# Graph attention, then GIN with MLPs, residuals and layer normalization

A Trainium2 kernel in raw Bass, and a series of changes to it. Each change is traced through the code, then its result is given.

The kernel runs eight chunks (`NC` = 8, four row tiles each) of masked graph attention, then eight chunks of GIN aggregation, small MLPs, a merge and a final normalization. The sync engine loads adjacency blocks into two `rows` slots. The vector engine thresholds and transposes them into the two halves of `maskT`. In the attention phase the scalar and vector engines write comparison steps into the four-slot `ring`, the tensor engine accumulates in `ps`, and gpsimd combines the copies in `sums`. In the GIN phase `gather` feeds `gin_layers` through `ps`, and `finish` normalizes each merged chunk in `res`, a view of `sums`, which gpsimd stores. Within the two phases the hand-overs are ordered by named semaphores whose awaited counts are linear in the chunk number `n`.

## The inputs

The reference program's inputs, by name, type and shape:

~~~text
x: float32 [4096, 128]
adj: float32 [4096, 4096]
L0_gnn_W: float32 [128, 128]
L0_gnn_a: float32 [4, 64]
L1_gnn_x2: float32 [4096, 128]
L1_gnn_eps1: float32 [1]
L1_gnn_eps2: float32 [1]
L1_gnn_W1: float32 [3, 128, 128]
L1_gnn_b1: float32 [3, 128]
L1_gnn_W2: float32 [3, 128, 128]
L1_gnn_b2: float32 [3, 128]
L1_gnn_Wm: float32 [128, 256]
L1_gnn_bm: float32 [128]
~~~

## The kernel

This version passes the check below.

~~~python
from contextlib import ExitStack
import concourse.bass as bass
from concourse import mybir
F32 = mybir.dt.float32
F16 = mybir.dt.float16
F8 = mybir.dt.float8e4
U8 = mybir.dt.uint8
I32 = mybir.dt.int32
ALU = mybir.AluOpType
ACT = mybir.ActivationFunctionType
X = mybir.AxisListType.X
RMAX = bass.bass_isa.ReduceOp.max
P = 128
Q = 32
NB = P // Q
K = 4
FP8_ONE = 56.0
STEP_GAIN = 2.0 ** 60
SPLIT = 2.0 ** 11
HP_TOP = 2.0 ** 13
Y_GAIN = 2.0 ** 10
RING = 4
ACT_STEPS = 10
SLOPE = 0.2
LN_EPS = 1e-5
def gat_gin_resnorm_kernel(nc, x, adj, w, a, x2, eps1, eps2, w1, b1, w2, b2, wm, bm, out):
    N, F = x.shape
    H, FH = a.shape[0], a.shape[1] // 2
    NT = N // P
    NC = NT // K
    CH = K * P
    JB = N // NB
    G = FH + 1
    HB = 4 * G
    ACC = H * HB + H * 2 * G
    BANK0 = 3 * HB
    L = w1.shape[0]
    with ExitStack() as ctx:
        def sb(name, shape, dt):
            return ctx.enter_context(nc.sbuf_tensor(name, shape, dt))
        def sem(name):
            return ctx.enter_context(nc.semaphore(name))
        s_dram = nc.dram_tensor("s_rows", [H, N], F32).ap()
        xs = sb("xs", [P, NT, F], F32)
        gat = sb("gat", [P, NT, F], F32)
        hv = sb("hv", [P, NT, H, HB], F16)
        rows = sb("rows", [P, 2, NB, JB], F32)
        mask = sb("mask", [P, 2, NB * JB], U8)
        maskT = sb("maskT", [P, 2, NC, CH], I32)
        ring = sb("ring", [P, RING, H, CH], I32)
        s_all = sb("s_all", [P, 2, H, CH], F32)
        sums = sb("sums", [P, K, ACC], F32)
        ident = sb("ident", [P, P], F32)
        wext = sb("wext", [P, F + 2 * H], F32)
        ds = sb("ds", [P, NT, 2 * H], F32)
        dneg = sb("dneg", [P, NT, H], F32)
        dbig = sb("dbig", [P, NT, H], F32)
        uw = sb("uw", [P, 2, NT, H], F32)
        top = sb("top", [P, H + 1], F32)
        topall = sb("topall", [P, H + 1], F32)
        hscale = sb("hscale", [P, 1], F32)
        rden = sb("rden", [P, K, H], F32)
        x2top = sb("x2top", [P, 4], F32)
        wt = sb("wt", [P, 2 * L + 2, P], F32)
        bias = sb("bias", [P, 2 * L], F32)
        bm_all = sb("bm_all", [P, F], F32)
        gain = sb("gain", [P, 2], F32)
        eps_all = sb("eps_all", [P, 2], F32)
        mean = sb("mean", [P, NT], F32)
        var = sb("var", [P, NT], F32)
        std = sb("std", [P, NT], F32)
        rstd = sb("rstd", [P, NT], F32)
        ps = ctx.enter_context(nc.psum_tensor("ps", [P, 8, 512], F32))
        flat_ring = ring[:].rearrange("p r h i -> p (r h i)").bitcast(F32)
        xT = flat_ring[:, 0:N]
        wraw = flat_ring[:, N:N + (2 * L + 2) * P].rearrange("p (l n) -> p l n", n=P)
        t_a = flat_ring[:, 0:NT * F].rearrange("p (t f) -> p t f", f=F)
        t_b = flat_ring[:, NT * F:2 * NT * F].rearrange("p (t f) -> p t f", f=F)
        s_rows = s_all[:].rearrange("p r h i -> p (r h i)")[0:H, :]
        flat_sums = sums[:].rearrange("p t n -> p (t n)")
        part = flat_sums[:, 0:2 * NT * G].rearrange("p (r t g) -> p r t g", r=2, g=G)
        a_all = flat_sums[:, 2 * NT * G:2 * NT * G + H * 2 * FH].rearrange("p (h f) -> p h f", h=H)
        vz = flat_sums[:, ACC * K - 2 * NT * H:ACC * K].rearrange("p (q t h) -> p q t h", q=2, h=H)
        yx = hv[:].rearrange("p t h n -> p (t h n)")[:, 0:4 * NT * F].rearrange(
            "p (q t f) -> p q t f", q=4, f=F)
        hid = s_all[:].rearrange("p r h i -> p (r h) i")
        res = flat_sums[:, 0:3 * K * F].rearrange("p (r k f) -> p r k f", r=3, f=F)
        ring8 = ring[:].rearrange("p r h i -> p (r h i)").bitcast(U8).rearrange(
            "p (r h i k) -> p r h i k", r=RING, h=H, k=K)
        ringf8 = ring[:].rearrange("p r h i -> p (r h i)").bitcast(F8).rearrange(
            "p (r h i k) -> p r h i k", r=RING, h=H, k=K)
        maskTf8 = maskT[:].rearrange("p r c i -> p (r c i)").bitcast(F8).rearrange(
            "p (r c i k) -> p r c i k", r=2, c=NC, k=K)
        x_v = x.rearrange("(b c w k) f -> b w c (k f)", b=NB, c=NC, w=Q)
        x2_v = x2.rearrange("(b c w k) f -> b w c (k f)", b=NB, c=NC, w=Q)
        out_v = out.rearrange("(b c w k) f -> c b w (k f)", b=NB, c=NC, w=Q)
        adj_v = adj.rearrange("(B c w k) (b j) -> c k b w B j", B=NB, c=NC, w=Q, b=NB)
        s_v = s_dram.rearrange("h (c i) -> c h i", i=CH)
        x_landed = sem("x_landed")
        w_landed = sem("w_landed")
        gin_w_landed = sem("gin_w_landed")
        x2_landed = sem("x2_landed")
        adj_landed = [sem(f"adj_landed{r}") for r in range(2)]
        s_stored = sem("s_stored")
        s_landed = [sem(f"s_landed{r}") for r in range(2)]
        out_stored = sem("out_stored")
        ident_zero = sem("ident_zero")
        ident_ready = sem("ident_ready")
        topall_ready = sem("topall_ready")
        wext_ready = sem("wext_ready")
        pe_pro = sem("pe_pro")
        act_pro = sem("act_pro")
        dve_pro = sem("dve_pro")
        chain = sem("chain")
        vz_ready = sem("vz_ready")
        uw_ready = sem("uw_ready")
        exp_ready = sem("exp_ready")
        part_ready = sem("part_ready")
        first_ready = sem("first_ready")
        rest_ready = sem("rest_ready")
        second_ready = sem("second_ready")
        masked = sem("masked")
        turned = sem("turned")
        act_steps = sem("act_steps")
        dve_steps = sem("dve_steps")
        b_ready = sem("b_ready")
        b_used = sem("b_used")
        acc_done = sem("acc_done")
        act_evac = sem("act_evac")
        dve_evac = sem("dve_evac")
        g_chain = sem("g_chain")
        den_ready = sem("den_ready")
        rden_ready = sem("rden_ready")
        combined = sem("combined")
        neg_ready = sem("neg_ready")
        elu_exp = sem("elu_exp")
        cent_ready = sem("cent_ready")
        sq_ready = sem("sq_ready")
        var_ready = sem("var_ready")
        std_ready = sem("std_ready")
        y_ready = sem("y_ready")
        y_first = sem("y_first")
        y_second = sem("y_second")
        x2_top = sem("x2_top")
        x2_topall = sem("x2_topall")
        x2_scale = sem("x2_scale")
        x2_first = sem("x2_first")
        x2_second = sem("x2_second")
        gin_done = sem("gin_done")
        hid_ready = sem("hid_ready")
        mlp_done = sem("mlp_done")
        merged = sem("merged")
        sum_ready = sem("sum_ready")
        o_sq = sem("o_sq")
        o_var = sem("o_var")
        o_std = sem("o_std")
        o_ready = sem("o_ready")
        passed = sem("passed")
        def wait(eng, s, value):
            if not isinstance(value, int) or value > 0:
                eng.wait_ge(s, value)
        def wait_apart(eng, counts):
            for q, v in counts:
                wait(eng, q, v)
            eng.sem_inc(passed, 1)
        def attention_chunks(eng, chunk):
            chunk(0, 0)
            chunk(1, 1)
            with eng.Fori(0, (NC - 2) // 2) as i:
                chunk(i * 2 + 2, 0)
                chunk(i * 2 + 3, 1)
        steps = [(k, h) for k in range(K) for h in range(H)]
        act_share, dve_share = steps[:ACT_STEPS], steps[ACT_STEPS:]
        block = ctx.enter_context(nc.Block())
        @block.sync
        def _(sp):
            sp.dma_start(wext[:, 0:F], w).then_inc(w_landed, 16)
            sp.dma_start(a_all, a.partition_broadcast(P)).then_inc(w_landed, 16)
            for b in range(NB):
                sp.dma_start(xs[b * Q:(b + 1) * Q, :, :].rearrange("p (c k) f -> p c (k f)", k=K),
                             x_v[b]).then_inc(x_landed, 16)
            def load_chunk(n, c):
                for t in range(K):
                    wait(sp, masked, n * K + t - 1)
                    for b in (0, 2, 1, 3):
                        sp.dma_start(rows[b * Q:(b + 1) * Q, t % 2, :, :],
                                     adj_v[c, t, b]).then_inc(adj_landed[t % 2], 16)
            for l in range(L):
                sp.dma_start(wraw[:, l, :], w1[l]).then_inc(gin_w_landed, 16)
                sp.dma_start(wraw[:, L + l, :], w2[l]).then_inc(gin_w_landed, 16)
            sp.dma_start(wraw[:, 2 * L:2 * L + 2, :],
                         wm.rearrange("o (q i) -> o q i", q=2)).then_inc(gin_w_landed, 16)
            with nc.allow_non_contiguous_dma("a bias per partition"):
                sp.dma_start(bias[:, 0:L], b1.rearrange("l f -> f l")).then_inc(gin_w_landed, 16)
                sp.dma_start(bias[:, L:2 * L], b2.rearrange("l f -> f l")).then_inc(gin_w_landed, 16)
            sp.dma_start(bm_all[:], bm.partition_broadcast(P)).then_inc(gin_w_landed, 16)
            sp.dma_start(eps_all[:, 0:1], eps1.partition_broadcast(P)).then_inc(gin_w_landed, 16)
            sp.dma_start(eps_all[:, 1:2], eps2.partition_broadcast(P)).then_inc(gin_w_landed, 16)
            load_chunk(0, 0)
            with sp.Fori(1, NC) as n:
                load_chunk(n, n)
            with sp.Fori(0, NC) as n:
                load_chunk(n + NC, n)
        @block.gpsimd
        def _(pool):
            pool.memset(ident[:], 0.0).then_inc(ident_zero, 1)
            pool.wait_ge(ident_zero, 1)
            pool.affine_select(out=ident[:], in_=ident[:], compare_op=ALU.not_equal, fill=1.0, base=0,
                               pattern=[[-1, P]], channel_multiplier=1).then_inc(ident_ready, 1)
            pool.wait_ge(dve_pro, NC + NC)
            pool.dma_start(s_dram, s_rows).then_inc(s_stored, 16)
            pool.wait_ge(dve_pro, NC + NC + 1)
            pool.partition_all_reduce(topall[:], top[:], P, RMAX).then_inc(topall_ready, 1)
            pool.wait_ge(s_stored, 16)
            for n in range(2):
                pool.dma_start(s_all[:, n, :, :], s_v[n].partition_broadcast(P)).then_inc(s_landed[n], 16)
            def load_s(n, par):
                pool.wait_ge(act_steps, (n - 1) * NC)
                pool.wait_ge(dve_steps, (n - 1) * NC)
                pool.dma_start(s_all[:, par, :, :],
                               s_v[n].partition_broadcast(P)).then_inc(s_landed[par], 16)
            def combine(n, last=False):
                o = sums[:].rearrange("p t n -> p t n")
                full = o[:, :, 0:H * HB].rearrange("p t (h q g) -> p t h q g", h=H, q=4)
                az = o[:, :, H * HB:ACC].rearrange("p t (h q g) -> p t h q g", h=H, q=2)
                base = n * 4
                pool.wait_ge(act_evac, n * K + K)
                pool.wait_ge(dve_evac, n * K + K)
                for t in range(K):
                    last = pool.tensor_tensor(full[:, t, :, 2:4, :], az[:, t, :, :, :],
                                              full[:, t, :, 2:4, :], ALU.subtract)
                last.then_inc(g_chain, 1)
                wait_apart(pool, [(g_chain, base + 1)])
                for t in range(K):
                    last = pool.tensor_scalar(full[:, t, :, 1:4:2, :], full[:, t, :, 1:4:2, :],
                                              1.0 / SPLIT, None, ALU.mult)
                last.then_inc(g_chain, 1)
                pool.wait_ge(g_chain, base + 2)
                for t in range(K):
                    last = pool.tensor_tensor(full[:, t, :, 0:4:2, :], full[:, t, :, 0:4:2, :],
                                              full[:, t, :, 1:4:2, :], ALU.add)
                last.then_inc(g_chain, 1)
                pool.wait_ge(g_chain, base + 3)
                for q in range(2):
                    last = pool.tensor_tensor(
                        full[:, :, :, 2 * q, :], full[:, :, :, 2 * q, :],
                        uw[:, q, bass.ds(n * K, K), :].unsqueeze(3).to_broadcast([P, K, H, G]), ALU.mult)
                last.then_inc(g_chain, 1)
                pool.wait_ge(g_chain, base + 4)
                pool.tensor_tensor(full[:, :, :, 0, :], full[:, :, :, 0, :], full[:, :, :, 2, :],
                                   ALU.add).then_inc(den_ready, 1)
                pool.wait_ge(den_ready, n + 1)
                pool.wait_ge(rden_ready, n + 1)
                pool.tensor_tensor(
                    gat[:, bass.ds(n * K, K), :].rearrange("p t (h g) -> p t h g", h=H),
                    full[:, :, :, 0, 0:FH],
                    rden[:].unsqueeze(3).to_broadcast([P, K, H, FH]), ALU.mult).then_inc(combined, 1)
            pool.wait_ge(uw_ready, 2)
            combine(0)
            load_s(2, 0)
            combine(1)
            load_s(3, 1)
            with pool.Fori(0, (NC - 4) // 2) as i:
                combine(i * 2 + 2)
                load_s(i * 2 + 4, 0)
                combine(i * 2 + 3)
                load_s(i * 2 + 5, 1)
            combine(NC - 2)
            combine(NC - 1)
            pool.wait_ge(b_used, NC * NC)
            for b in range(NB):
                pool.dma_start(t_b[b * Q:(b + 1) * Q, :, :].rearrange("p (c k) f -> p c (k f)", k=K),
                               x2_v[b]).then_inc(x2_landed, 16)
            pool.wait_ge(x2_top, 1)
            pool.partition_all_reduce(x2top[:, 1:2], x2top[:, 0:1], P, RMAX).then_inc(x2_topall, 1)
            with pool.Fori(0, NC) as n:
                pool.wait_ge(o_ready, n + 1)
                for b in range(NB):
                    pool.dma_start(out_v[n, b],
                                   res[b * Q:(b + 1) * Q, 2, :, :].rearrange("p k f -> p (k f)")
                                   ).then_inc(out_stored, 16)
                pool.wait_ge(out_stored, (n + 1) * 16 * NB)
        @block.tensor
        def _(pe):
            pe.wait_ge(ident_ready, 1)
            pe.wait_ge(x_landed, 16 * NB)
            for g in range(NC):
                for k in range(K):
                    last = pe.transpose(ps[:, g, k * P:(k + 1) * P], xs[:, g * K + k, :], ident[:])
                last.then_inc(pe_pro, 1)
            pe.wait_ge(wext_ready, 1)
            for g in range(NC):
                pe.wait_ge(act_pro, g + 1)
                if g >= 4:
                    pe.wait_ge(act_pro, NC + g - 4 + 1)
                    pe.wait_ge(dve_pro, g - 4 + 1)
                if g == 0:
                    pe.wait_ge(act_pro, NC)
                for half in range(2):
                    bank = 2 * (g % 4) + half
                    for k in range(2):
                        t = g * K + 2 * half + k
                        last = pe.matmul(ps[:, bank, k * 256:k * 256 + F + 2 * H], xT[:, t * P:(t + 1) * P],
                                         wext[:], start=(k == 0), stop=(k == 1), skip_group_check=True)
                last.then_inc(pe_pro, 1)
            pe.wait_ge(act_pro, 2 * NC)
            pe.wait_ge(dve_pro, NC)
            for g in range(NC):
                pe.matmul(ps[0:H, g, :], wext[:, F + H:F + 2 * H], xT[:, g * CH:(g + 1) * CH],
                          start=True, stop=True).then_inc(pe_pro, 1)
            pe.wait_ge(gin_w_landed, 16 * (2 * L + 6))
            pe.wait_ge(dve_pro, 2 * NC)
            for j in range(2 * L + 2):
                last = pe.transpose(ps[:, j // 4, (j % 4) * P:(j % 4 + 1) * P], wraw[:, j, :], ident[:])
            last.then_inc(pe_pro, 1)
            pe.wait_ge(second_ready, 2 * H)
            pe.wait_ge(act_pro, 2 * NC + 1)
            def attend(n, par):
                for c in range(NC):
                    m = n * NC + c
                    wait_apart(pe, [(b_ready, m + 1)])
                    for t in range(K):
                        if c == 0:
                            wait_apart(pe, [(act_evac, n * K + (t + 1 - K)),
                                            (dve_evac, n * K + (t + 1 - K))])
                        for k in range(K):
                            cols = slice(t * P, (t + 1) * P)
                            for h in range(H):
                                bank, at = (2 * t, h * HB) if h < 3 else (2 * t + 1, 0)
                                mm = pe.matmul(ps[:, bank, at:at + HB], ringf8[:, c % RING, h, cols, k],
                                               hv[:, c * K + k, h, :],
                                               start=(c == 0 and k == 0 and h in (0, 3)),
                                               stop=(c == NC - 1 and k == K - 1), skip_group_check=True)
                            if t == K - 1 and k == K - 1:
                                mm.then_inc(b_used, 1)
                            mm = pe.matmul(ps[:, 2 * t + 1, HB:HB + H * 2 * G], maskTf8[:, par, c, cols, k],
                                           hv[:, c * K + k, :, 2 * G:4 * G],
                                           start=False, stop=(c == NC - 1 and k == K - 1),
                                           skip_group_check=True)
                        if c == NC - 1:
                            mm.then_inc(acc_done, 1)
            attention_chunks(pe, attend)
            def layers(n):
                def layer(l):
                    for q in range(2):
                        pe.wait_ge(hid_ready, n * (2 * L + 2) + 2 * l + q + 1)
                        pe.matmul(ps[:, 4 + q, :], wt[:, q * L + l, :], hid[:, 2 * q + l % 2, :],
                                  start=True, stop=True).then_inc(mlp_done, 1)
                def merge():
                    pe.wait_ge(hid_ready, n * (2 * L + 2) + 2 * L + 2)
                    wait(pe, sum_ready, n)
                    for k in range(K):
                        for q in range(2):
                            mm = pe.matmul(ps[:, 6, k * F:(k + 1) * F],
                                           hid[:, 2 * q + L % 2, k * P:(k + 1) * P], wt[:, 2 * L + q, :],
                                           start=(k == 0 and q == 0), stop=(q == 1), skip_group_check=True)
                    mm.then_inc(merged, 1)
                return [lambda l=l: layer(l) for l in range(L)] + [merge]
            def gather(n, par, before):
                work = layers(before) if before is not None else []
                wait_apart(pe, [(turned, n * K + (NC * K + K))])
                for c in range(NC):
                    if c == 0:
                        wait_apart(pe, [(hid_ready, n * (2 * L + 2) + (2 - 2 * (2 * L + 2)))])
                    for k in range(K):
                        for q in range(4):
                            mm = pe.matmul(ps[:, 2 * par + q // 2, :], yx[:, q, c * K + k, :],
                                           maskTf8[:, par, c, :, k],
                                           start=(c == 0 and k == 0 and q % 2 == 0),
                                           stop=(c == NC - 1 and k == K - 1 and q % 2 == 1))
                    if c == NC - 1:
                        mm.then_inc(gin_done, 1)
                    if work and c % 2 == 1:
                        work.pop(0)()
            pe.wait_ge(y_second, 1)
            pe.wait_ge(x2_second, 1)
            pe.wait_ge(act_evac, NC * K)
            pe.wait_ge(dve_evac, NC * K)
            gather(0, 0, None)
            gather(1, 1, 0)
            with pe.Fori(0, (NC - 2) // 2) as i:
                gather(i * 2 + 2, 0, i * 2 + 1)
                gather(i * 2 + 3, 1, i * 2 + 2)
            for step in layers(NC - 1):
                step()
        @block.scalar
        def _(act):
            for g in range(NC):
                act.wait_ge(pe_pro, g + 1)
                act.activation(xT[:, g * CH:(g + 1) * CH], ps[:, g, :], ACT.Copy).then_inc(act_pro, 1)
            for g in range(NC):
                act.wait_ge(pe_pro, NC + g + 1)
                for half in range(2):
                    t = g * K + 2 * half
                    last = act.activation(
                        gat[:, t:t + 2, :],
                        ps[:, 2 * (g % 4) + half, :].rearrange("p (k n) -> p k n", k=2)[:, :, 0:F], ACT.Copy)
                last.then_inc(act_pro, 1)
            act.wait_ge(exp_ready, 1)
            act.activation(vz[:, 0], ds[:, :, 0:H], ACT.Exp).then_inc(vz_ready, 1)
            act.activation(vz[:, 1], ds[:, :, 0:H], ACT.Exp, scale=SLOPE).then_inc(vz_ready, 1)
            act.wait_ge(exp_ready, 3)
            act.activation(uw[:, 0], uw[:, 0], ACT.Exp).then_inc(uw_ready, 1)
            act.activation(uw[:, 1], uw[:, 1], ACT.Exp, scale=-1.0).then_inc(uw_ready, 1)
            for j in range(2 * H):
                h, q = j // 2, j % 2
                act.wait_ge(part_ready, j + 1)
                act.activation(hv[:, :, h, 2 * q * G:(2 * q + 1) * G], part[:, j % 2],
                               ACT.Copy).then_inc(first_ready, 1)
                act.wait_ge(rest_ready, j + 1)
                act.activation(hv[:, :, h, (2 * q + 1) * G:(2 * q + 2) * G], part[:, j % 2],
                               ACT.Copy, scale=SPLIT).then_inc(second_ready, 1)
            act.wait_ge(pe_pro, 3 * NC + 1)
            act.activation(wt[:].rearrange("p l n -> p (l n)"),
                           ps[:, 0:2, :].rearrange("p b n -> p (b n)"), ACT.Copy).then_inc(act_pro, 1)
            act.wait_ge(act_pro, 2 * NC + 1)
            def evacuate(n):
                wait(act, combined, n)
                for t in range(K):
                    act.wait_ge(acc_done, n * K + (t + 1))
                    act.activation(sums[:, t, 0:BANK0], ps[:, 2 * t, 0:BANK0],
                                   ACT.Copy).then_inc(act_evac, 1)
            def compare(n, par):
                for c in range(NC):
                    m = n * NC + c
                    counts = [(b_used, m + (1 - RING))]
                    if c == 0:
                        counts.append((s_landed[par], (n + (2 - par)) * 8))
                    wait_apart(act, counts)
                    for k, h in act_share:
                        last = act.activation(ringf8[:, c % RING, h, :, k], s_all[:, par, h, :],
                                              ACT.Sigmoid, bias=dbig[:, c * K + k, h:h + 1],
                                              scale=STEP_GAIN, saturate=False)
                    last.then_inc(act_steps, 1)
                    if c == 1 and not (isinstance(n, int) and n == 0):
                        evacuate(n - 1)
            attention_chunks(act, compare)
            evacuate(NC - 1)
            act.wait_ge(neg_ready, 1)
            act.activation(t_a, t_a, ACT.Exp).then_inc(elu_exp, 1)
            act.wait_ge(x2_scale, 1)
            act.activation(yx[:, 2], t_b, ACT.Copy, scale=x2top[:, 2:3]).then_inc(x2_first, 1)
            act.wait_ge(cent_ready, 1)
            act.activation(t_a, xs[:], ACT.Square).then_inc(sq_ready, 1)
            act.wait_ge(var_ready, 1)
            act.activation(std[:], var[:], ACT.Sqrt).then_inc(std_ready, 1)
            act.wait_ge(y_ready, 1)
            act.activation(yx[:, 0], xs[:], ACT.Copy, scale=Y_GAIN).then_inc(y_first, 1)
            def gin_layers(n, par):
                base = n * (2 * L + 2)
                act.wait_ge(gin_done, n + 1)
                for q in range(2):
                    wait(act, merged, n)
                    act.activation(hid[:, 2 * q, :], ps[:, 2 * par + q, :], ACT.Copy,
                                   scale=gain[:, q:q + 1]).then_inc(hid_ready, 1)
                for l in range(L):
                    for q in range(2):
                        act.wait_ge(mlp_done, n * 2 * L + 2 * l + q + 1)
                        act.activation(hid[:, 2 * q + (l + 1) % 2, :], ps[:, 4 + q, :], ACT.Relu,
                                       bias=bias[:, q * L + l:q * L + l + 1]).then_inc(hid_ready, 1)
                act.wait_ge(o_var, n + 1)
                act.activation(std[:, 0:K], var[:, 0:K], ACT.Sqrt).then_inc(o_std, 1)
            gin_layers(0, 0)
            gin_layers(1, 1)
            with act.Fori(0, (NC - 2) // 2) as i:
                gin_layers(i * 2 + 2, 0)
                gin_layers(i * 2 + 3, 1)
        @block.vector
        def _(dve):
            links = [0]
            def link(ins):
                links[0] += 1
                ins.then_inc(chain, 1)
                dve.wait_ge(chain, links[0])
            dve.wait_ge(w_landed, 32)
            wv = wext[:, 0:F].rearrange("p (h f) -> p h f", h=H)
            for q, at in ((1, F), (0, F + H)):
                link(dve.tensor_tensor(part[:, 0, 0:H, 0:FH], wv, a_all[:, :, q * FH:(q + 1) * FH], ALU.mult))
                last = dve.tensor_reduce(wext[:, at:at + H], part[:, 0, 0:H, 0:FH], X, ALU.add)
                if q == 1:
                    link(last)
            last.then_inc(wext_ready, 1)
            for g in range(NC):
                dve.wait_ge(act_pro, NC + g + 1)
                for half in range(2):
                    t = g * K + 2 * half
                    last = dve.tensor_copy(
                        ds[:, t:t + 2, :],
                        ps[:, 2 * (g % 4) + half, :].rearrange("p (k n) -> p k n", k=2)[:, :, F:F + 2 * H])
                last.then_inc(dve_pro, 1)
            for g in range(NC):
                dve.wait_ge(pe_pro, 2 * NC + g + 1)
                dve.tensor_copy(s_rows[:, g * CH:(g + 1) * CH], ps[0:H, g, :]).then_inc(dve_pro, 1)
            dve.wait_ge(dve_pro, NC)
            dve.wait_ge(act_pro, 2 * NC)
            dve.tensor_reduce(top[:, 0:H], ds[:, :, 0:H].rearrange("p t h -> p h t"), X, ALU.max)
            dve.tensor_scalar(dneg[:], ds[:, :, 0:H], -1.0, None, ALU.mult)
            link(dve.tensor_scalar(dbig[:], ds[:, :, 0:H], STEP_GAIN, None, ALU.mult))
            dve.tensor_reduce(top[:, H:H + 1], gat[:].rearrange("p t f -> p (t f)"), X, ALU.max,
                              apply_absolute_value=True).then_inc(dve_pro, 1)
            dve.wait_ge(topall_ready, 1)
            dall = topall[:, 0:H].unsqueeze(1).to_broadcast([P, NT, H])
            link(dve.tensor_tensor(ds[:, :, H:2 * H], ds[:, :, H:2 * H], dall, ALU.add))
            dve.tensor_tensor(ds[:, :, 0:H], ds[:, :, 0:H], dall, ALU.subtract).then_inc(exp_ready, 1)
            dve.tensor_scalar(uw[:, 0], ds[:, :, H:2 * H], 1.0 - SLOPE, 0.0, ALU.mult,
                              ALU.min).then_inc(exp_ready, 1)
            dve.tensor_scalar(uw[:, 1], ds[:, :, H:2 * H], 1.0 - SLOPE, 0.0, ALU.mult,
                              ALU.max).then_inc(exp_ready, 1)
            link(dve.tensor_scalar(topall[:, H:H + 1], topall[:, H:H + 1], 1e-30, None, ALU.max))
            link(dve.reciprocal(hscale[:], topall[:, H:H + 1]))
            link(dve.tensor_scalar(gat[:], gat[:], hscale[:, 0:1], None, ALU.mult))
            dve.wait_ge(vz_ready, 2)
            link(dve.tensor_scalar(vz.rearrange("p q t h -> p (q t h)"),
                                   vz.rearrange("p q t h -> p (q t h)"), HP_TOP, None, ALU.mult))
            for j in range(2 * H):
                h, q = j // 2, j % 2
                wait(dve, second_ready, j - 1)
                dve.tensor_copy(part[:, j % 2, :, FH], vz[:, q, :, h])
                dve.tensor_tensor(part[:, j % 2, :, 0:FH], gat[:, :, h * FH:(h + 1) * FH],
                                  vz[:, q, :, h:h + 1].to_broadcast([P, NT, FH]),
                                  ALU.mult).then_inc(part_ready, 1)
                dve.wait_ge(part_ready, j + 1)
                dve.wait_ge(first_ready, j + 1)
                dve.tensor_tensor(part[:, j % 2], part[:, j % 2], hv[:, :, h, 2 * q * G:(2 * q + 1) * G],
                                  ALU.subtract).then_inc(rest_ready, 1)
            def turn(n, par, t):
                s = n * K + t
                dve.wait_ge(adj_landed[t % 2], (n * 2 + (t // 2 + 1)) * 16 * NB)
                wait(dve, turned, s - 1)
                dve.tensor_scalar(mask[:, t % 2, :], rows[:, t % 2, :, :].rearrange("p b j -> p (b j)"),
                                  0.0, FP8_ONE, ALU.is_gt, ALU.mult).then_inc(masked, 1)
                dve.wait_ge(masked, s + 1)
                dve.transpose(
                    maskT[:, par, :, t * P:(t + 1) * P].rearrange("p c (b i) -> p b c i", b=NB),
                    mask[:, t % 2, :].bitcast(I32).rearrange("p (b c w) -> p b c w", b=NB, w=Q)
                ).then_inc(turned, 1)
            for t in range(K):
                turn(0, 0, t)
            def evacuate(n):
                wait(dve, combined, n)
                for t in range(K):
                    dve.wait_ge(acc_done, n * K + (t + 1))
                    dve.tensor_copy(sums[:, t, BANK0:ACC], ps[:, 2 * t + 1, 0:ACC - BANK0]).then_inc(dve_evac, 1)
            def reciprocals(n):
                dve.wait_ge(den_ready, n + 1)
                dve.reciprocal(rden[:], sums[:, :, 0:H * HB].rearrange("p t (h n) -> p t h n", h=H)[:, :, :, FH]
                               ).then_inc(rden_ready, 1)
            def mask_group(n, par, c):
                m = n * NC + c
                dve.wait_ge(act_steps, m + 1)
                dve.wait_ge(dve_steps, m + 1)
                dve.tensor_tensor(ring[:, c % RING], ring[:, c % RING],
                                  maskT[:, par, c:c + 1, :].to_broadcast([P, H, CH]),
                                  ALU.bitwise_and).then_inc(b_ready, 1)
            def compare(n, par):
                first = isinstance(n, int) and n == 0
                for c in range(NC):
                    m = n * NC + c
                    wait(dve, b_used, m + (1 - RING))
                    if c == 0:
                        dve.wait_ge(s_landed[par], (n + (2 - par)) * 8)
                        dve.wait_ge(turned, n * K + K)
                    for k, h in dve_share:
                        last = dve.tensor_scalar(ring8[:, c % RING, h, :, k], s_all[:, par, h, :],
                                                 dneg[:, c * K + k, h:h + 1], FP8_ONE, ALU.is_gt, ALU.mult)
                    last.then_inc(dve_steps, 1)
                    if c > 0:
                        mask_group(n, par, c - 1)
                    if c == 1 and not first:
                        evacuate(n - 1)
                    if c == 4 and not first:
                        reciprocals(n - 1)
                    if c % 2 == 1:
                        if c == 1:
                            wait(dve, acc_done, n * K)
                        turn(n + 1, 1 - par, c // 2)
                mask_group(n, par, NC - 1)
            dve.wait_ge(act_pro, 2 * NC + 1)
            attention_chunks(dve, compare)
            evacuate(NC - 1)
            reciprocals(NC - 1)
            am = topall[:, H:H + 1]
            dve.wait_ge(combined, NC)
            dve.wait_ge(b_used, NC * NC)
            dve.tensor_scalar(t_a, gat[:], am, 0.0, ALU.mult, ALU.min).then_inc(neg_ready, 1)
            link(dve.tensor_scalar(gat[:], gat[:], am, 0.0, ALU.mult, ALU.max))
            link(dve.tensor_tensor(xs[:], xs[:], gat[:], ALU.add))
            dve.wait_ge(x2_landed, 16 * NB)
            dve.tensor_reduce(x2top[:, 0:1], t_b.rearrange("p t f -> p (t f)"), X, ALU.max,
                              apply_absolute_value=True).then_inc(x2_top, 1)
            dve.wait_ge(elu_exp, 1)
            link(dve.scalar_tensor_tensor(out=xs[:], in0=t_a, scalar=-1.0, in1=xs[:],
                                          op0=ALU.add, op1=ALU.add))
            dve.wait_ge(x2_topall, 1)
            link(dve.tensor_scalar(x2top[:, 1:2], x2top[:, 1:2], 1e-30, None, ALU.max))
            link(dve.tensor_scalar(x2top[:, 3:4], x2top[:, 1:2], 1.0 / HP_TOP, None, ALU.mult))
            dve.reciprocal(x2top[:, 2:3], x2top[:, 3:4]).then_inc(x2_scale, 1)
            link(dve.tensor_reduce(mean[:], xs[:], X, ALU.add))
            link(dve.tensor_scalar(mean[:], mean[:], 1.0 / F, None, ALU.mult))
            dve.tensor_tensor(xs[:], xs[:], mean[:].unsqueeze(2).to_broadcast([P, NT, F]),
                              ALU.subtract).then_inc(cent_ready, 1)
            dve.wait_ge(x2_first, 1)
            dve.scalar_tensor_tensor(out=yx[:, 3], in0=t_b, scalar=x2top[:, 2:3], in1=yx[:, 2],
                                     op0=ALU.mult, op1=ALU.subtract).then_inc(x2_second, 1)
            dve.wait_ge(sq_ready, 1)
            link(dve.tensor_reduce(var[:], t_a, X, ALU.add))
            dve.tensor_scalar(var[:], var[:], 1.0 / F, LN_EPS, ALU.mult, ALU.add).then_inc(var_ready, 1)
            dve.wait_ge(std_ready, 1)
            link(dve.reciprocal(rstd[:], std[:]))
            dve.tensor_tensor(xs[:], xs[:], rstd[:].unsqueeze(2).to_broadcast([P, NT, F]),
                              ALU.mult).then_inc(y_ready, 1)
            dve.wait_ge(gin_w_landed, 16 * (2 * L + 6))
            dve.tensor_scalar(gain[:, 0:1], eps_all[:, 0:1], 2.0, 1.0 / Y_GAIN, ALU.add, ALU.mult)
            dve.tensor_scalar(gain[:, 1:2], eps_all[:, 1:2], 2.0, x2top[:, 3:4], ALU.add, ALU.mult)
            dve.wait_ge(y_ready, 1)
            dve.wait_ge(y_first, 1)
            dve.scalar_tensor_tensor(out=yx[:, 1], in0=xs[:], scalar=Y_GAIN, in1=yx[:, 0],
                                     op0=ALU.mult, op1=ALU.subtract).then_inc(y_second, 1)
            link(dve.tensor_tensor(xs[:], xs[:], bm_all[:].unsqueeze(1).to_broadcast([P, NT, F]), ALU.add))
            def finish(n):
                cen, sq, o = res[:, 0], res[:, 1], res[:, 2]
                at = n * 5
                base = links[0]
                wait(dve, o_ready, n)
                dve.wait_ge(merged, n + 1)
                dve.tensor_tensor(cen, ps[:, 6, :].rearrange("p (k f) -> p k f", k=K),
                                  xs[:, bass.ds(n * K, K), :], ALU.add).then_inc(sum_ready, 1)
                dve.wait_ge(sum_ready, n + 1)
                dve.tensor_reduce(mean[:, 0:K], cen, X, ALU.add).then_inc(chain, 1)
                dve.wait_ge(chain, at + (base + 1))
                dve.tensor_scalar(mean[:, 0:K], mean[:, 0:K], 1.0 / F, None, ALU.mult).then_inc(chain, 1)
                dve.wait_ge(chain, at + (base + 2))
                dve.tensor_tensor(cen, cen, mean[:, 0:K].unsqueeze(2).to_broadcast([P, K, F]),
                                  ALU.subtract).then_inc(chain, 1)
                dve.wait_ge(chain, at + (base + 3))
                dve.tensor_tensor(sq, cen, cen, ALU.mult).then_inc(chain, 1)
                dve.wait_ge(chain, at + (base + 4))
                dve.tensor_reduce(var[:, 0:K], sq, X, ALU.add).then_inc(o_sq, 1)
                dve.wait_ge(o_sq, n + 1)
                dve.tensor_scalar(var[:, 0:K], var[:, 0:K], 1.0 / F, LN_EPS, ALU.mult,
                                  ALU.add).then_inc(o_var, 1)
                dve.wait_ge(o_std, n + 1)
                dve.reciprocal(rstd[:, 0:K], std[:, 0:K]).then_inc(chain, 1)
                dve.wait_ge(chain, at + (base + 5))
                wait(dve, out_stored, n * (16 * NB))
                dve.tensor_tensor(o, cen, rstd[:, 0:K].unsqueeze(2).to_broadcast([P, K, F]),
                                  ALU.mult).then_inc(o_ready, 1)
            def gin_chunk(n, par):
                wait(dve, gin_done, n)
                if not (isinstance(n, int) and n == NC - 1):
                    for t in range(K):
                        turn(n + (NC + 1), 1 - par, t)
                if not (isinstance(n, int) and n == 0):
                    finish(n - 1)
            gin_chunk(0, 0)
            gin_chunk(1, 1)
            with dve.Fori(0, (NC - 4) // 2) as i:
                gin_chunk(i * 2 + 2, 0)
                gin_chunk(i * 2 + 3, 1)
            gin_chunk(NC - 2, 0)
            gin_chunk(NC - 1, 1)
            finish(NC - 1)
_INS = ['x', 'adj', 'L0_gnn_W', 'L0_gnn_a', 'L1_gnn_x2', 'L1_gnn_eps1', 'L1_gnn_eps2', 'L1_gnn_W1',
        'L1_gnn_b1', 'L1_gnn_W2', 'L1_gnn_b2', 'L1_gnn_Wm', 'L1_gnn_bm']
_OUTS = [((4096, 128), 'float32')]
def kernel(**inputs):
    import numpy as _np
    import concourse.bacc as _bacc
    from concourse import mybir as _mybir
    from concourse.bass_utils import run_bass_kernel_spmd as _run
    nc = _bacc.Bacc("TRN2", target_bir_lowering=False, num_devices=1)
    arrays, args = {}, []
    for name in _INS:
        a = _np.ascontiguousarray(inputs[name])
        arrays[f"in_{name}_dram"] = a
        args.append(nc.dram_tensor(f"in_{name}_dram", a.shape, _mybir.dt.from_np(a.dtype), kind="ExternalInput").ap())
    for i, (shape, dtype) in enumerate(_OUTS):
        dt = _mybir.dt.from_np(_np.dtype(dtype))
        args.append(nc.dram_tensor(f"out_{i}_dram", shape, dt, kind="ExternalOutput").ap())
    gat_gin_resnorm_kernel(nc, *args)
    r = _run(nc, [arrays], core_ids=[0])
    got = tuple(r.results[0][f"out_{i}_dram"] for i in range(len(_OUTS)))
    return got[0]
~~~

## The check

Each version is built for the chip and then run in the instruction-level simulator with its race detector on. The run must end, and the outputs must be finite and agree with the reference within bounds. A version can fail by a data race (a PSUM bank conflict among them), a semaphore race, a deadlock, NaN or inf, wrong values, a read of memory that it has not written, or a refusal by the build. The simulator fills memory that was never written with NaN and refuses most reads of bytes that still belong to an earlier tile.

## Change 1, to the kernel above

~~~diff
--- before.py
+++ after.py
@@ -460,11 +460,9 @@
                                        bias=bias[:, q * L + l:q * L + l + 1]).then_inc(hid_ready, 1)
                 act.wait_ge(o_var, n + 1)
                 act.activation(std[:, 0:K], var[:, 0:K], ACT.Sqrt).then_inc(o_std, 1)
-            gin_layers(0, 0)
-            gin_layers(1, 1)
-            with act.Fori(0, (NC - 2) // 2) as i:
-                gin_layers(i * 2 + 2, 0)
-                gin_layers(i * 2 + 3, 1)
+            with act.Fori(0, NC // 2) as i:
+                gin_layers(i * 2, 0)
+                gin_layers(i * 2 + 1, 1)
         @block.vector
         def _(dve):
             links = [0]
~~~

The scalar engine's two peeled `gin_layers` calls and its loop over the remaining chunks become one `Fori` over all `NC // 2` pairs. Two things are to be checked: whether the `merged` wait that `gin_layers` now emits for the first chunk is satisfied before any merge has run, and whether `par` still selects the `ps` banks that `gather` filled for each chunk.

`wait` drops a wait only when `value` is an integer not above 0. With `n` now `i * 2`, the first trip emits `merged >= 0`, which a counter standing at 0 already meets. Each merge raises `merged` by one, so chunks 1 to 7 wait for 1 to 7, the same counts as before. Chunk 0 therefore needs no merge ahead of it, and no circle forms.

`act.Fori(0, NC // 2)` makes four trips and issues chunks 0 to 7 once each, even chunks with `par` 0 and odd chunks with `par` 1. On the tensor engine `gather(0, 0, None)`, `gather(1, 1, 0)` and the loop pairs follow the same parity. `gather` writes banks `2 * par + q // 2`, so 0 and 1 or 2 and 3, and raises `gin_done` once, on its last aggregation matmul.

`gin_layers` waits for `gin_done` at `n + 1` and reads `ps[:, 2 * par + q, :]`, the same two banks. Its `mlp_done` and `o_var` counts are linear in `n` and take the same values, and each call still raises `hid_ready` eight times.

Verdict: it passes the check.

Result: the version passed the check.

## Change 2, on top of change 1

~~~diff
--- before.py
+++ after.py
@@ -165,10 +165,10 @@
             eng.sem_inc(passed, 1)
         def attention_chunks(eng, chunk):
             chunk(0, 0)
-            chunk(1, 1)
             with eng.Fori(0, (NC - 2) // 2) as i:
+                chunk(i * 2 + 1, 1)
                 chunk(i * 2 + 2, 0)
-                chunk(i * 2 + 3, 1)
+            chunk(NC - 1, 1)
         steps = [(k, h) for k in range(K) for h in range(H)]
         act_share, dve_share = steps[:ACT_STEPS], steps[ACT_STEPS:]
         block = ctx.enter_context(nc.Block())
@@ -182,7 +182,7 @@
             def load_chunk(n, c):
                 for t in range(K):
                     wait(sp, masked, n * K + t - 1)
-                    for b in (0, 2, 1, 3):
+                    for b in range(NB):
                         sp.dma_start(rows[b * Q:(b + 1) * Q, t % 2, :, :],
                                      adj_v[c, t, b]).then_inc(adj_landed[t % 2], 16)
             for l in range(L):
@@ -256,15 +256,11 @@
                     full[:, :, :, 0, 0:FH],
                     rden[:].unsqueeze(3).to_broadcast([P, K, H, FH]), ALU.mult).then_inc(combined, 1)
             pool.wait_ge(uw_ready, 2)
-            combine(0)
-            load_s(2, 0)
-            combine(1)
-            load_s(3, 1)
-            with pool.Fori(0, (NC - 4) // 2) as i:
-                combine(i * 2 + 2)
-                load_s(i * 2 + 4, 0)
-                combine(i * 2 + 3)
-                load_s(i * 2 + 5, 1)
+            with pool.Fori(0, (NC - 2) // 2) as i:
+                combine(i * 2)
+                load_s(i * 2 + 2, 0)
+                combine(i * 2 + 1)
+                load_s(i * 2 + 3, 1)
             combine(NC - 2)
             combine(NC - 1)
             pool.wait_ge(b_used, NC * NC)
@@ -619,7 +615,6 @@
                 cen, sq, o = res[:, 0], res[:, 1], res[:, 2]
                 at = n * 5
                 base = links[0]
-                wait(dve, o_ready, n)
                 dve.wait_ge(merged, n + 1)
                 dve.tensor_tensor(cen, ps[:, 6, :].rearrange("p (k f) -> p k f", k=K),
                                   xs[:, bass.ds(n * K, K), :], ALU.add).then_inc(sum_ready, 1)
@@ -645,18 +640,15 @@
                                   ALU.mult).then_inc(o_ready, 1)
             def gin_chunk(n, par):
                 wait(dve, gin_done, n)
-                if not (isinstance(n, int) and n == NC - 1):
-                    for t in range(K):
-                        turn(n + (NC + 1), 1 - par, t)
+                for t in range(K):
+                    turn(n + (NC + 1), 1 - par, t)
                 if not (isinstance(n, int) and n == 0):
                     finish(n - 1)
             gin_chunk(0, 0)
-            gin_chunk(1, 1)
-            with dve.Fori(0, (NC - 4) // 2) as i:
+            with dve.Fori(0, (NC - 2) // 2) as i:
+                gin_chunk(i * 2 + 1, 1)
                 gin_chunk(i * 2 + 2, 0)
-                gin_chunk(i * 2 + 3, 1)
-            gin_chunk(NC - 2, 0)
-            gin_chunk(NC - 1, 1)
+            finish(NC - 2)
             finish(NC - 1)
 _INS = ['x', 'adj', 'L0_gnn_W', 'L0_gnn_a', 'L1_gnn_x2', 'L1_gnn_eps1', 'L1_gnn_eps2', 'L1_gnn_W1',
         'L1_gnn_b1', 'L1_gnn_W2', 'L1_gnn_b2', 'L1_gnn_Wm', 'L1_gnn_bm']
~~~

The attention, `combine` and `gin_chunk` loops are re-peeled, the `rows` loads go in plain order, `turn` becomes unconditional, and `finish` drops its `o_ready` wait. Two things are to be checked: whether `finish` can overwrite `cen` and `rstd` safely without that wait, and whether the re-peeled loops still issue every chunk once, with each `turn` matched by loads counted on `adj_landed`.

`finish` ends with a multiply into `o` that reads `cen` and `rstd` and raises only `o_ready`. The next `finish` starts by writing `cen`, which is `res[:, 0]` in `sums`. Within the loop four `turn` calls lie between them. Each waits for `masked` at `s + 1`, raised by an instruction behind that multiply in VectorE's strict FIFO. `rstd` is covered by the `sum_ready` wait.

After the loop, `finish(5)` is followed directly by `finish(NC - 2)`, whose only wait before writing `cen` is `merged >= 7`. That merge needs `sum_ready` at 6 and `hid_ready`, and the scalar engine behind it needs `o_var` at 6. All of these precede the multiply. The Trainium skill ("VectorE: DVE Perf Modes") calls the gap between Vector instructions no data-visibility fence. The write to `sums` races with the multiply's read.

The second place holds. Attention issues 0, 1 to 6 and 7, and `combine` issues 0 to 5, 6 and 7. The last `turn` is for mask chunk 15, where 32 × 64 = 2048 matches the loads.

Verdict: it fails with a data race.

Result: the version failed with a data race.

~~~text
RaceCondition: Single-core race (core 0)
WRITE(sums) without proper synchronization with prior op READ(sums) which is DVE instruction #754, but this WRITE is only synchronized with DVE instructions through #753.
Prior Instruction I-5692 : DVE TensorTensor wait:S[out_stored]>=R[DVE_tmp_5689] out=[dt.float32@sums_set+1024:[[3168, 128], [1, 512]]] in=[dt.float32@sums_set:[[3168, 128], [1, 512]], dt.float32@rstd_set:[[32, 128], [1, 4], [0, 128]]] op=AluOpType.mult  update:S[o_ready]++1
Current Instruction I-5696 : DVE TensorTensor wait:S[merged]>=7 out=[dt.float32@sums_set:[[3168, 128], [1, 512]]] in=[dt.float32@ps_set+3072:[[4096, 128], [1, 512]], dt.float32@xs_set+3072:[[4096, 128], [1, 512]]] op=AluOpType.add  update:S[sum_ready]++1
~~~

## Change 3, to the kernel above

~~~diff
--- before.py
+++ after.py
@@ -647,9 +647,8 @@
                                   ALU.mult).then_inc(o_ready, 1)
             def gin_chunk(n, par):
                 wait(dve, gin_done, n)
-                if not (isinstance(n, int) and n == NC - 1):
-                    for t in range(K):
-                        turn(n + (NC + 1), 1 - par, t)
+                for t in range(K):
+                    turn(n + (NC + 1), 1 - par, t)
                 if not (isinstance(n, int) and n == 0):
                     finish(n - 1)
             gin_chunk(0, 0)
~~~

The guard that skipped the `turn` calls in `gin_chunk` for the last chunk is removed, so every chunk issues them. Two things are to be checked: whether the `maskT` half written by each `turn` is no longer being read by `gather`, and whether `adj_landed` reaches the count that every `turn` waits for, given the loads that the sync engine issues.

`gin_chunk(NC - 1, 1)` first waits for `gin_done` at 7, so `gather(6)` has finished with half 0 of `maskT`, while `gather(7)` reads half 1. The newly issued `turn(16, 0, t)` targets half 0, which nobody reads any more, so the first place holds.

The sync engine calls `load_chunk` for `n` 0 to 7 and 8 to 15. Each chunk loads slot 0 twice with four DMAs of 16, so `adj_landed[0]` ends at 16 × 2 × 64 = 2048. `turn(16, 0, 0)` waits for (32 + 1) × 64 = 2112, and the sync engine has no load left.

The vector engine stops there, ahead of `finish(6)`. `o_var` stays at 6, so the scalar engine waits in `gin_layers(6)` for 7 and never reaches chunk 7. The tensor engine, after merging chunk 6, needs `hid_ready` at 57 with eight raised per chunk, 56 in all. Gpsimd has stored six chunks and waits for `o_ready` at 7. Every other engine with work left waits, directly or through the scalar engine, on the vector engine, which waits on loads that do not exist.

Verdict: it deadlocks.

Result: the version deadlocked.

~~~text
DeadlockException: Deadlock detected!
simulate(): machine quiescent with 30 timeline(s) still parked — deadlock:
  The program has branches, so an instruction said to be still to come may never run.
  Core 0: DVE is stuck at I-5877 (EventSemaphore, just before kernel.py:530): adj_landed0 (Sem104) is 2048 and must be >= 2112. Everything found on this core that adds to it has run; SP I-262 (DMACopy, kernel.py:186) is the last in program order.
  Core 0: ACT is stuck at I-4771 (Activation, kernel.py:462): o_var (Sem158) is 6 and must be >= 7. DVE I-5910 (TensorScalarPtr, kernel.py:640) would add 1, but comes 19 instructions after I-5877, where DVE is stuck; 1 more ins
~~~

## Change 4, on top of change 1

~~~diff
--- before.py
+++ after.py
@@ -165,10 +165,10 @@
             eng.sem_inc(passed, 1)
         def attention_chunks(eng, chunk):
             chunk(0, 0)
-            chunk(1, 1)
             with eng.Fori(0, (NC - 2) // 2) as i:
+                chunk(i * 2 + 1, 1)
                 chunk(i * 2 + 2, 0)
-                chunk(i * 2 + 3, 1)
+            chunk(NC - 1, 1)
         steps = [(k, h) for k in range(K) for h in range(H)]
         act_share, dve_share = steps[:ACT_STEPS], steps[ACT_STEPS:]
         block = ctx.enter_context(nc.Block())
@@ -256,15 +256,11 @@
                     full[:, :, :, 0, 0:FH],
                     rden[:].unsqueeze(3).to_broadcast([P, K, H, FH]), ALU.mult).then_inc(combined, 1)
             pool.wait_ge(uw_ready, 2)
-            combine(0)
-            load_s(2, 0)
-            combine(1)
-            load_s(3, 1)
-            with pool.Fori(0, (NC - 4) // 2) as i:
-                combine(i * 2 + 2)
-                load_s(i * 2 + 4, 0)
-                combine(i * 2 + 3)
-                load_s(i * 2 + 5, 1)
+            with pool.Fori(0, (NC - 2) // 2) as i:
+                combine(i * 2)
+                load_s(i * 2 + 2, 0)
+                combine(i * 2 + 1)
+                load_s(i * 2 + 3, 1)
             combine(NC - 2)
             combine(NC - 1)
             pool.wait_ge(b_used, NC * NC)
@@ -645,18 +641,15 @@
                                   ALU.mult).then_inc(o_ready, 1)
             def gin_chunk(n, par):
                 wait(dve, gin_done, n)
-                if not (isinstance(n, int) and n == NC - 1):
-                    for t in range(K):
-                        turn(n + (NC + 1), 1 - par, t)
+                for t in range(K):
+                    turn(n + (NC + 1), 1 - par, t)
                 if not (isinstance(n, int) and n == 0):
                     finish(n - 1)
             gin_chunk(0, 0)
-            gin_chunk(1, 1)
-            with dve.Fori(0, (NC - 4) // 2) as i:
+            with dve.Fori(0, (NC - 2) // 2) as i:
+                gin_chunk(i * 2 + 1, 1)
                 gin_chunk(i * 2 + 2, 0)
-                gin_chunk(i * 2 + 3, 1)
-            gin_chunk(NC - 2, 0)
-            gin_chunk(NC - 1, 1)
+            finish(NC - 2)
             finish(NC - 1)
 _INS = ['x', 'adj', 'L0_gnn_W', 'L0_gnn_a', 'L1_gnn_x2', 'L1_gnn_eps1', 'L1_gnn_eps2', 'L1_gnn_W1',
         'L1_gnn_b1', 'L1_gnn_W2', 'L1_gnn_b2', 'L1_gnn_Wm', 'L1_gnn_bm']
~~~

The attention, `combine` and `gin_chunk` loops are re-peeled around different first and last chunks, and `turn` in `gin_chunk` loses its guard. Two things are to be checked: whether `gin_chunk` issues exactly the `turn` calls for which the sync engine loads `rows`, and whether the paired `attend`, `compare`, `combine` and `load_s` calls keep each chunk's number, parity and semaphore counts.

The sync engine loads sixteen mask chunks, 0 to 15, and each adds 2 × 64 to either `adj_landed`. The opening calls make `turn(0, 0, t)`, and `compare(n)` makes `turn(n + 1, ...)` for chunks 1 to 8. `gin_chunk(0, 0)` makes chunk 9, and three trips over `i * 2 + 1` and `i * 2 + 2` make 10 to 15. The last slot-0 wait is (30 + 2) × 64 = 2048, exactly the final count. `gather(7)` waits for `turned` at 64, which is 16 × 4. No call receives the integer `NC - 1`, so the removed guard had nothing to stop.

`attention_chunks` gives 0 with parity 0, then 1 to 6 alternating 1 and 0, then 7 with parity 1. `combine` runs 0 to 5 in the loop, then 6 and 7, and adds four to `g_chain` each time, matching `base = n * 4`. `load_s` covers 2 to 7, even chunks into half 0. Chunk `i * 2 + 1` waits for `s_landed[1]` at 16(i + 1), meaning the opening load plus i refills. `finish` runs 0 to 5, 6 and 7, each behind `o_ready` at `n`.

Verdict: it passes the check.

Result: the version passed the check.

## Change 5, on top of change 4

~~~diff
--- before.py
+++ after.py
@@ -182,7 +182,7 @@
             def load_chunk(n, c):
                 for t in range(K):
                     wait(sp, masked, n * K + t - 1)
-                    for b in (0, 2, 1, 3):
+                    for b in range(NB):
                         sp.dma_start(rows[b * Q:(b + 1) * Q, t % 2, :, :],
                                      adj_v[c, t, b]).then_inc(adj_landed[t % 2], 16)
             for l in range(L):
@@ -256,11 +256,15 @@
                     full[:, :, :, 0, 0:FH],
                     rden[:].unsqueeze(3).to_broadcast([P, K, H, FH]), ALU.mult).then_inc(combined, 1)
             pool.wait_ge(uw_ready, 2)
-            with pool.Fori(0, (NC - 2) // 2) as i:
-                combine(i * 2)
-                load_s(i * 2 + 2, 0)
-                combine(i * 2 + 1)
-                load_s(i * 2 + 3, 1)
+            combine(0)
+            load_s(2, 0)
+            combine(1)
+            load_s(3, 1)
+            with pool.Fori(0, (NC - 4) // 2) as i:
+                combine(i * 2 + 2)
+                load_s(i * 2 + 4, 0)
+                combine(i * 2 + 3)
+                load_s(i * 2 + 5, 1)
             combine(NC - 2)
             combine(NC - 1)
             pool.wait_ge(b_used, NC * NC)
~~~

The four `rows` loads of a step are issued in plain partition order, and the gpsimd loop again peels its first two `combine` and `load_s` pairs. Two things are to be checked: whether `load_s` still refills each half of `s_all` only after both `compare` streams have finished with it, and whether each `adj_landed` wait still covers all four loads.

`load_s(n, par)` waits for `act_steps` and `dve_steps` at `(n - 1) * NC`. Each chunk raises both by 8, with the increment on the last instruction of a group on a strict FIFO engine. So the wait means that chunks 0 to n − 2 are done on both engines, and chunk n − 2 was the last user of half `par`. The peeled calls ask for 8 and 16. Two trips of the loop ask for 24, 32, 40 and 48 while loading chunks 4 to 7. `combine` runs 0, 1, 2 to 5, then 6 and 7, so every chunk appears once, and `g_chain` grows by four per call as `base` assumes.

A step's four loads each add 16 to `adj_landed[t % 2]`. `turn` waits for `(n * 2 + (t // 2 + 1)) * 16 * NB`, the full 64 of its own step on top of all earlier ones. The next loads into that slot wait for this step's `masked` increment, so they cannot supply part of the count. The full sum therefore names all four DMAs, whichever was issued first.

Verdict: it passes the check.

Result: the version passed the check.

## Change 6, on top of change 4

~~~diff
--- before.py
+++ after.py
@@ -182,7 +182,7 @@
             def load_chunk(n, c):
                 for t in range(K):
                     wait(sp, masked, n * K + t - 1)
-                    for b in (0, 2, 1, 3):
+                    for b in range(NB):
                         sp.dma_start(rows[b * Q:(b + 1) * Q, t % 2, :, :],
                                      adj_v[c, t, b]).then_inc(adj_landed[t % 2], 16)
             for l in range(L):
@@ -641,15 +641,18 @@
                                   ALU.mult).then_inc(o_ready, 1)
             def gin_chunk(n, par):
                 wait(dve, gin_done, n)
-                for t in range(K):
-                    turn(n + (NC + 1), 1 - par, t)
+                if not (isinstance(n, int) and n == NC - 1):
+                    for t in range(K):
+                        turn(n + (NC + 1), 1 - par, t)
                 if not (isinstance(n, int) and n == 0):
                     finish(n - 1)
             gin_chunk(0, 0)
-            with dve.Fori(0, (NC - 2) // 2) as i:
-                gin_chunk(i * 2 + 1, 1)
+            gin_chunk(1, 1)
+            with dve.Fori(0, (NC - 4) // 2) as i:
                 gin_chunk(i * 2 + 2, 0)
-            finish(NC - 2)
+                gin_chunk(i * 2 + 3, 1)
+            gin_chunk(NC - 2, 0)
+            gin_chunk(NC - 1, 1)
             finish(NC - 1)
 _INS = ['x', 'adj', 'L0_gnn_W', 'L0_gnn_a', 'L1_gnn_x2', 'L1_gnn_eps1', 'L1_gnn_eps2', 'L1_gnn_W1',
         'L1_gnn_b1', 'L1_gnn_W2', 'L1_gnn_b2', 'L1_gnn_Wm', 'L1_gnn_bm']
~~~

The `rows` loads are issued in plain partition order, and the vector engine's `gin_chunk` sequence is peeled at both ends again with its last-chunk guard restored. Two things are to be checked: whether the `turn` calls stop at the last chunk for which `adj_landed` is raised, and whether the reordered loads reach the `rows` partitions that the mask step expects before it reads them.

`gin_chunk(n, par)` calls `turn(n + (NC + 1), 1 - par, t)`. The sequence is now 0, 1, then two trips giving 2 to 5, then 6 and 7. Chunks 0 to 6 produce mask chunks 9 to 15. For the integer 7 the restored guard skips the calls. The opening calls and attention produced chunks 0 to 8, so sixteen chunks are turned and sixteen are loaded. The last slot-0 wait is 32 × 64 = 2048, equal to what the loads add. `finish` runs 0 to 5 inside the chunks, 6 inside `gin_chunk(7)`, and 7 at the end, each from 1 on behind its `o_ready` wait.

The loads of one step write `rows[b * Q:(b + 1) * Q, t % 2, :, :]` from `adj_v[c, t, b]`, so each value of `b` owns 32 partitions and issue order decides no address. The mask step waits until its step's 64 increments are complete. A slot's next loads wait for `masked` to pass the step that read it, so at most four loads per semaphore are in flight and none can stand in for another.

Verdict: it passes the check.

Result: the version passed the check.

## Change 7, on top of change 4

~~~diff
--- before.py
+++ after.py
@@ -182,7 +182,7 @@
             def load_chunk(n, c):
                 for t in range(K):
                     wait(sp, masked, n * K + t - 1)
-                    for b in (0, 2, 1, 3):
+                    for b in range(NB):
                         sp.dma_start(rows[b * Q:(b + 1) * Q, t % 2, :, :],
                                      adj_v[c, t, b]).then_inc(adj_landed[t % 2], 16)
             for l in range(L):
@@ -475,7 +475,7 @@
                     link(last)
             last.then_inc(wext_ready, 1)
             for g in range(NC):
-                dve.wait_ge(act_pro, NC + g + 1)
+                dve.wait_ge(pe_pro, NC + g + 1)
                 for half in range(2):
                     t = g * K + 2 * half
                     last = dve.tensor_copy(
@@ -603,19 +603,17 @@
             link(dve.reciprocal(rstd[:], std[:]))
             dve.tensor_tensor(xs[:], xs[:], rstd[:].unsqueeze(2).to_broadcast([P, NT, F]),
                               ALU.mult).then_inc(y_ready, 1)
-            dve.wait_ge(gin_w_landed, 16 * (2 * L + 6))
-            dve.tensor_scalar(gain[:, 0:1], eps_all[:, 0:1], 2.0, 1.0 / Y_GAIN, ALU.add, ALU.mult)
-            dve.tensor_scalar(gain[:, 1:2], eps_all[:, 1:2], 2.0, x2top[:, 3:4], ALU.add, ALU.mult)
             dve.wait_ge(y_ready, 1)
             dve.wait_ge(y_first, 1)
             dve.scalar_tensor_tensor(out=yx[:, 1], in0=xs[:], scalar=Y_GAIN, in1=yx[:, 0],
                                      op0=ALU.mult, op1=ALU.subtract).then_inc(y_second, 1)
+            dve.tensor_scalar(gain[:, 0:1], eps_all[:, 0:1], 2.0, 1.0 / Y_GAIN, ALU.add, ALU.mult)
+            dve.tensor_scalar(gain[:, 1:2], eps_all[:, 1:2], 2.0, x2top[:, 3:4], ALU.add, ALU.mult)
             link(dve.tensor_tensor(xs[:], xs[:], bm_all[:].unsqueeze(1).to_broadcast([P, NT, F]), ALU.add))
             def finish(n):
                 cen, sq, o = res[:, 0], res[:, 1], res[:, 2]
                 at = n * 5
                 base = links[0]
-                wait(dve, o_ready, n)
                 dve.wait_ge(merged, n + 1)
                 dve.tensor_tensor(cen, ps[:, 6, :].rearrange("p (k f) -> p k f", k=K),
                                   xs[:, bass.ds(n * K, K), :], ALU.add).then_inc(sum_ready, 1)
~~~

The `rows` loads are reordered, the `ds` copies wait on `pe_pro` rather than `act_pro`, the `gain` computation moves after `y_second` without its `gin_w_landed` wait, and `finish` drops its `o_ready` wait. Two things are to be checked: whether the vector and scalar engines may read the same `ps` banks unordered, and whether `gain` is written before `gin_layers` reads it.

The scalar copy into `gat` reads columns 0 to 127 of each half of bank `2 * (g % 4) + half` after `pe_pro` reaches `NC + g + 1`. The vector copy into `ds` now waits for that same count and reads columns 128 to 135 of each half, on the same 128 partitions. At g = 0 both are released by `pe_pro` at 9 and both open with bank 0. What the scalar engine knows of the vector engine comes through `wext_ready`, which was raised before the copy. The Trainium skill ("PSUM — Partial Sum Buffer") counts two engines reading one bank and quadrant at once as a collision, disjoint columns included. This is a race on `ps`, and on the chip an error.

`gain` is faulty too. `y_second` is raised ahead of both `gain` writes, which raise nothing, and the scalar engine's read follows only through `gather` and `gin_done`. `finish(NC - 2)` also rewrites `cen` straight after the loop's last `finish` without `o_ready`. Both lie beyond the attention phase, so the bank clash in the prologue is met first.

Verdict: it fails with a data race.

Result: the version failed with a data race.

~~~text
PsumBankConflict: PSUM bank conflict (core 0): Activation READ(ps) and the earlier DVE READ(ps) both use PSUM bank 0, partitions 0-31, and nothing orders them: the earlier instruction is DVE instruction #5 and engine Activation is only synchronized with DVE instructions through #4. Two engines may not access one 2048-byte PSUM bank within the same 32-partition quadrant at the same time, reads included and whether or not their bytes overlap (here partitions 0-127 on DVE and 0-127 on Activation): the bank is one single-ported RAM per partition and the hardware does not arbitrate. On trn2 the NEFF runs to completion and NRT reports TRAINIUM_NC_ERROR_TYPE_PSUM_COLLISION (NRT_EXEC_COMPLETED_WITH_ERR, code 1004), a colliding read can return corrupted data and a colliding Activation or DVE write is mostly dropped; measured for every pairing of a PE write, an Activation read or write and a DVE read or write in one block, clean across quadrants and across banks. Order the two with a semaphore wait, or put them on different banks. (neuron-cc's scheduler fences such pairs, in a pass concourse does not run; Tile serializes the accesses to each PSUM bank.)
[cut]
~~~

## Change 8, on top of change 4

~~~diff
--- before.py
+++ after.py
@@ -182,7 +182,7 @@
             def load_chunk(n, c):
                 for t in range(K):
                     wait(sp, masked, n * K + t - 1)
-                    for b in (0, 2, 1, 3):
+                    for b in range(NB):
                         sp.dma_start(rows[b * Q:(b + 1) * Q, t % 2, :, :],
                                      adj_v[c, t, b]).then_inc(adj_landed[t % 2], 16)
             for l in range(L):
@@ -456,9 +456,11 @@
                                        bias=bias[:, q * L + l:q * L + l + 1]).then_inc(hid_ready, 1)
                 act.wait_ge(o_var, n + 1)
                 act.activation(std[:, 0:K], var[:, 0:K], ACT.Sqrt).then_inc(o_std, 1)
-            with act.Fori(0, NC // 2) as i:
-                gin_layers(i * 2, 0)
-                gin_layers(i * 2 + 1, 1)
+            gin_layers(0, 0)
+            gin_layers(1, 1)
+            with act.Fori(0, (NC - 2) // 2) as i:
+                gin_layers(i * 2 + 2, 0)
+                gin_layers(i * 2 + 3, 1)
         @block.vector
         def _(dve):
             links = [0]
~~~

The `rows` loads are issued in plain partition order, and the scalar engine's `gin_layers` loop has its first two chunks peeled again. Two things are to be checked: whether the peeled calls and the loop cover every chunk once with the `par` that `gather` uses, and whether `adj_landed` still counts all four loads before `turn` reads `rows`.

`gin_layers(0, 0)`, `gin_layers(1, 1)` and three trips of `i * 2 + 2` and `i * 2 + 3` issue chunks 0 to 7 once, with `par` equal to the chunk's parity. `gather` uses the same pairing, filling banks 0 and 1 for even chunks and 2 and 3 for odd ones, and raises `gin_done` once per chunk. `gin_layers` reads `ps[:, 2 * par + q, :]` after `gin_done` reaches `n + 1`. For integer 0 `wait` emits no `merged` wait, and none is needed because no earlier chunk occupies `hid` in this phase. Chunks 1 to 7 wait for `merged` at 1 to 7.

A load step adds 4 × 16 = 64 to `adj_landed[t % 2]`, and `turn` waits for 64 times the number of uses of that slot so far, its own included. Loads for the next use wait until `masked` shows that this step has been read, so no foreign increment can complete the sum. Every `b` writes its own 32 partitions from `adj_v[c, t, b]`, so the issue order changes neither contents nor count.

Verdict: it passes the check.

Result: the version passed the check.
